# A change to a kernel

A Trainium2 kernel in raw Bass. Each change is traced through the code before it is run; then its result is given, and at the end why.

## The inputs

The reference program's inputs, by name, type and shape:

~~~text
x: float32 [64, 64, 128]
ctx_1024: float32 [64, 64, 128]
mask_BxS2_fk1: float32 [64, 64]
mask_BxS2_ik0: int32 [64, 64]
L0_xattn_Wq: float32 [128, 1024]
L0_xattn_Wk: float32 [128, 1024]
L0_xattn_Wv: float32 [128, 1024]
L0_xattn_Wo: float32 [1024, 128]
L0_ffn_rW1: float32 [128, 512]
L0_ffn_rb1: float32 [512]
L0_ffn_rW2: float32 [512, 512]
L0_ffn_rb2: float32 [512]
L0_ffn_rW3: float32 [512, 8]
L0_ffn_rb3: float32 [8]
L0_ffn_eW1: float32 [8, 128, 512]
L0_ffn_eb1: float32 [8, 512]
L0_ffn_eW2: float32 [8, 512, 128]
L0_ffn_eb2: float32 [8, 128]
L1_xattn_q_w: float32 [128, 128]
L1_xattn_q_b: float32 [128]
L1_xattn_k_w: float32 [128, 128]
L1_xattn_k_b: float32 [128]
L1_xattn_v_w: float32 [128, 128]
L1_xattn_v_b: float32 [128]
L1_ffn_kernel: bfloat16 [128, 128]
L1_ffn_input_scale: float32 [1]
L1_ffn_kernel_scale: float32 [1]
L1_ffn_bias: bfloat16 [128]
L2_xattn_Wq: float32 [128, 128]
L2_xattn_bq: float32 [128]
L2_xattn_Wk: float32 [128, 128]
L2_xattn_bk: float32 [128]
L2_xattn_Wv: float32 [128, 128]
L2_xattn_bv: float32 [128]
L2_xattn_Wo: float32 [128, 128]
L2_xattn_bo: float32 [128]
L2_ffn_router_w: float32 [8, 128]
L2_ffn_w1: float32 [8, 512, 128]
L2_ffn_b1: float32 [8, 512]
L2_ffn_w2: float32 [8, 128, 512]
L2_ffn_b2: float32 [8, 128]
L3_xattn_q_w: float32 [128, 128]
L3_xattn_q_b: float32 [128]
L3_xattn_k_w: float32 [128, 128]
L3_xattn_k_b: float32 [128]
L3_xattn_v_w: float32 [128, 128]
L3_xattn_v_b: float32 [128]
L3_xattn_o_w: float32 [128, 128]
L3_xattn_o_b: float32 [128]
L3_ffn_router_w: float32 [8, 128]
L3_ffn_experts_bias: float32 [8]
L3_ffn_w1: float32 [8, 128, 256]
L3_ffn_w3: float32 [8, 128, 256]
L3_ffn_w2: float32 [8, 256, 128]
L3_ffn_sw1: float32 [1, 128, 256]
L3_ffn_sw3: float32 [1, 128, 256]
L3_ffn_sw2: float32 [1, 256, 128]
~~~

## The kernel

This version passes the check below. Parts that the changes do not touch are left out, as marked.

~~~python
from contextlib import ExitStack
import numpy as np
import concourse.bass as bass
from concourse import mybir
F32 = mybir.dt.float32
F32R = mybir.dt.float32r
BF16 = mybir.dt.bfloat16
U32 = mybir.dt.uint32
I32 = mybir.dt.int32
ALU = mybir.AluOpType
ACT = mybir.ActivationFunctionType
AX = mybir.AxisListType.X
P = 128
# ... lines 14 to 22 left out
UTOK = UNIT * P
EXPERTS = 8
# ... lines 25 to 71 left out
    def inside(self, n):
        return self.i is not None or 0 <= self.off < n
# ... lines 74 to 79 left out
    first = (lag + unroll - 1) // unroll * unroll
# ... lines 81 to 90 left out
    at = u.at(k, c)
# ... lines 92 to 97 left out
        self.bank = [stack.enter_context(nc.psum_tensor(f"bank{n}", [P, 512], F32)) for n in range(8)]
# ... lines 99 to 128 left out
NEWTON_STEPS = 3
# ... lines 130 to 153 left out
def normalize(core, u, out, rstd, sem, k=1, c=0):
    at = u.at(k, c)
    one = slice(at, at + 1) if isinstance(at, int) else bass.ds(at, 1)
    ins = core.nc.vector.tensor_scalar(out, tile_of(core.x, u, k, c), core.mean[:, one], rstd[:, one],
                                       ALU.subtract, ALU.mult)
    if sem is not None:
        ins.then_inc(sem, 1)
def allocate(core, names, stack=None):
    for group in names:
        core.groups[group] = GROUPS[group]
        core.loaded[group] = core.sem("loaded_" + group)
        core.loads[group] = DMA_INC * len(GROUPS[group])
# ... lines 166 to 184 left out
QUARTERS = 4
def quarter_stats(core, dve, q):
    tiles = TILES // QUARTERS
    dve.wait_ge(core.loaded_x[q], DMA_INC)
    for t in range(q * tiles, (q + 1) * tiles):
        ins = core.nc.vector.bn_stats(core.stats[:, t], core.x[:, t])
# ... lines 191 to 193 left out
    core.loaded_x = [core.sem(f"loaded_x{q}") for q in range(QUARTERS)]
    tiles = TILES // QUARTERS
# ... lines 196 to 229 left out
        xhat = sb("xhat", [P, 2, P])
# ... lines 231 to 244 left out
        xhat_ready, xt_made, high_taken, low_taken = sem("xhat_ready"), sem("xt_made"), sem("high_taken"), sem("low_taken")
        q_made, q_taken, k_made, k_taken = sem("q_made"), sem("q_taken"), sem("k_made"), sem("k_taken")
        v_made, v_taken = sem("v_made"), sem("v_taken")
# ... lines 248 to 251 left out
        settled, tile_stats = sem("settled"), sem("tile_stats")
        s_bank, p_bank, t_bank, o_bank = core.bank[0:2], core.bank[2:4], core.bank[4:6], core.bank[6:8]
# ... lines 254 to 429 left out
                def project(bank, chunks, high, low, rows_high, rows_low, made):
                    for k, f in enumerate(chunks):
                        at, out = slice(f * P, f * P + P), bank[:, k * 2 * P:(k + 1) * 2 * P]
                        nc.tensor.matmul(out, high[:, at], rows_high[:], start=True, stop=False)
                        nc.tensor.matmul(out, low[:, at], rows_high[:], start=False, stop=False)
                        ins = nc.tensor.matmul(out, high[:, at], rows_low[:], start=False, stop=True)
                    ins.then_inc(made, 1)
# ... lines 437 to 520 left out
                            ins = nc.tensor.transpose(t_bank[0][:, t * P:(t + 1) * P], xhat[:, t], w["ident"][:])
# ... lines 522 to 526 left out
        core.nc.tensor.matmul(bank[:], core.w["route_lower"][:], moving, start=True, stop=True)
DUOS = TILES // 2
def duo_of(buffer, u):
    at = u.at(2, 0)
    span = slice(at, at + 2) if isinstance(at, int) else bass.ds(at, 2)
    return buffer[:, span, :]
def narrow_attention(core, name, over_keys, masked_keys, later=(), early=True):
# ... lines 534 to 546 left out
        xhat = [sb(f"xhat{n}", [P, 2, P]) for n in range(2)]
        x_t = sb("x_t", [P, 2 * P])
# ... lines 549 to 573 left out
        xhat_ready, xt_made, xt_taken = sem("xhat_ready"), sem("xt_made"), sem("xt_taken")
# ... lines 575 to 577 left out
        v_made, v_taken = sem("v_made"), sem("v_taken")
# ... lines 579 to 583 left out
        pt_bank = core.bank[4:6]
        p_bank = core.bank[6]
        h_bank = core.bank[7] if over_keys else core.bank[4]
# ... lines 587 to 705 left out
                def tops(u, banks):
                    for j in banks:
                        if j == 0:
                            dve.wait_ge(scored, u.at(1, 1))
                        nc.vector.tensor_reduce(top[:, j], s_bank[j][:].rearrange("p (n k) -> p n k", k=SEQ), AX, ALU.max
                                                ).then_inc(topped, 1)
# ... lines 712 to 888 left out
                        ins = nc.tensor.transpose(h_bank[:, t * P:(t + 1) * P], heads[:, t], w["ident"][:])
                    ins.then_inc(ht_made, 1)
                def x_back(u):
                    pe.wait_ge(xhat_ready, u.at(1, 1))
                    if u.past(2):
                        pe.wait_ge(v_taken, u.at(1, -1))
                    if u.past(1):
                        pe.wait_ge(qk_taken, u.at(2, 0))
                    for t in range(2):
                        ins = nc.tensor.transpose(p_bank[:, t * P:(t + 1) * P], xhat[u.parity][:, t], w["ident"][:])
                    ins.then_inc(xt_made, 1)
# ... lines 900 to 912 left out
                def outputs(u):
                    pe.wait_ge(ht_taken, u.at(1, 1))
                    if over_keys:
                        for t in range(2):
                            ins = nc.tensor.matmul(y_of(t), heads_t[:, t], w[name + "_wo"][:], start=True, stop=True)
                    else:
                        if u.past(1):
                            pe.wait_ge(added, u.at(1, 0))
                        terms = [(g, x) for g in range(2) for x in range(2)]
                        for t in range(2):
                            for n, (g, x) in enumerate(terms):
                                for b in range(2):
                                    ins = nc.tensor.matmul(y_bank[half(b), 256 + t * P:256 + (t + 1) * P],
                                                           heads_t[:, t, g, half(x)], rows_w[:, g, x, b],
                                                           start=(n == 0), stop=(n == len(terms) - 1))
                    ins.then_inc(made_y, 1)
                def project(u):
                    pe.wait_ge(xt_taken, u.at(1, 1))
                    pe.wait_ge(ctx_landed[u.off % 4], u.minus(u.off % 4).at(4, DMA_INC))
                    context = ctx[u.off % 4][:].rearrange(flat)
                    rows, cols = (x_t[:], context) if over_keys else (context, x_t[:])
                    nc.tensor.matmul(p_bank[:, 256:512], w[col_w][:], cols, start=True, stop=True)
                    nc.tensor.matmul(p_bank[:, 0:256], w[row_w][:], rows, start=True, stop=True).then_inc(projected, 1)
# ... lines 936 to 1017 left out
    at = u.at(UNIT, 0)
# ... lines 1019 to 1061 left out
        xt_made, xt_taken, made_y, y_cast = sem("xt_made"), sem("xt_taken"), sem("made_y"), sem("y_cast")
# ... lines 1063 to 1075 left out
                nc.vector.tensor_copy(ident_bf[:], w["ident"][:])
# ... lines 1077 to 1203 left out
BLOCKS = 2 * TILES + EXPERTS
# ... lines 1205 to 1209 left out
def sparse_experts(core, name, out=None):
# ... lines 1211 to 1222 left out
    with ExitStack() as stack:
# ... lines 1224 to 1226 left out
        xhat = [sb(f"xhat{n}", [P, UNIT, P]) for n in range(4)]
        logits_t = [sb(f"logits_t{n}", [P, P]) for n in range(2)]
        x_t = sb("x_t", [P, UNITS if gated else 2, UTOK])
        logits = sb("logits", [P, TILES, EXPERTS])
        match = sb("match", [P, TILES, EXPERTS])
        best = sb("best", [P, 2, TILES])
        first = sb("first", [P, TILES])
        one_hot = sb("one_hot", [P, 2, TILES, EXPERTS])
        chosen = sb("chosen", [P, TILES * EXPERTS], BF16)
        per_tile = sb("per_tile", [P, 2])
        before = sb("before", [P, 2, (TILES + 1) * EXPERTS], BF16)
# ... lines 1238 to 1241 left out
        ranks = sb("ranks", [P, TILES, EXPERTS])
        placed = sb("placed", [P, 2, TILES, EXPERTS])
# ... lines 1244 to 1254 left out
        dest, source = sb("dest", [P, BLOCKS], U32), sb("source", [P, BLOCKS], U32)
# ... lines 1256 to 1269 left out
        xt_made, xt_taken = sem("xt_made"), sem("xt_taken")
        lt_made, lt_taken, logits_made = sem("lt_made"), sem("lt_taken"), sem("logits_made")
        route, counted, ranked = sem("route"), sem("counted"), sem("ranked")
# ... lines 1273 to 1291 left out
        place = {b: n for n, (routed, b) in enumerate(order) if routed}
        items = lambda n: order[n] if 0 <= n < len(order) else None
        with nc.Block() as block:
# ... lines 1295 to 1334 left out
            def _(dve):
# ... lines 1336 to 1435 left out
                for n in range(len(order) + 2):
# ... lines 1437 to 1443 left out
                    if items(n - 2):
                        m = n - 2
                        routed, b = items(m)
# ... lines 1447 to 1481 left out
            def _(act):
                arrived(core, act, name, "route")
                def take_logits(u):
                    act.wait_ge(lt_made, u + 1)
                    if u >= 2:
                        act.wait_ge(logits_made, u - 1)
                    nc.scalar.copy(logits_t[u % 2][:], lt_bank[u % 2][:, 0:P]).then_inc(lt_taken, 1)
                for u in range(UNITS):
                    act.wait_ge(xt_made, u + 1)
                    if u >= 2 and not gated:
                        act.wait_ge(lt_made, u - 1)
                    nc.scalar.copy(x_t[:, u if gated else u % 2], core.bank[u % 2][:]).then_inc(xt_taken, 1)
# ... lines 1494 to 1505 left out
                def stage(b):
                    e = act.value_load(expert_of[0:1, b:b + 1], min_val=first_e, max_val=first_e + EXPERTS - 1)
                    if b >= STAGED:
                        act.wait_ge(y_taken, place[b - STAGED] + 1)
# ... lines 1510 to 1515 left out
                for n in range(len(order) + 1):
                    if items(n) and items(n)[0]:
                        b = items(n)[1]
                        act.wait_ge(turned, b + 1)
                        if b >= 2:
                            act.wait_ge(hid_made, place[b - 2] + 1)
                        nc.scalar.copy(xb_t[b % 2][:], turn_bank[b % 2][:, 0:P]).then_inc(turn_taken, 1)
                    if items(n - 1):
                        m = n - 1
                        routed, b = items(m)
# ... lines 1526 to 1549 left out
            def _(pe):
                arrived(core, pe, "ident", name, "route")
                def make_logits(u):
                    pe.wait_ge(xt_taken, u + 1)
                    if u >= 2:
                        pe.wait_ge(lt_taken, u - 1)
                    for t in range(UNIT):
                        ins = nc.tensor.matmul(lt_bank[u % 2][32 * t:32 * t + 32, 0:P], w[name + "_rw"][:],
                                               x_t[:, u if gated else u % 2, t * P:(t + 1) * P], start=True, stop=True)
                    ins.then_inc(lt_made, 1)
                def turn_logits(u):
                    pe.wait_ge(lt_taken, u + 1)
                    at = u % (UNITS // 2) * P
                    nc.tensor.transpose(logits_bank[2 * u // UNITS][:, at:at + P], logits_t[u % 2][:], w["ident"][:]).then_inc(logits_made, 1)
                for u in range(UNITS + 2):
                    if u < UNITS:
                        pe.wait_ge(xhat_ready, u + 1)
                        if u >= 2:
                            pe.wait_ge(xt_taken, u - 1)
                        for t in range(UNIT):
                            ins = nc.tensor.transpose(core.bank[u % 2][:, t * P:(t + 1) * P], xhat[u % 4][:, t], w["ident"][:])
                        ins.then_inc(xt_made, 1)
# ... lines 1572 to 1578 left out
                    ins = nc.tensor.matmul(rank_bank[:, 300 + c:301 + c], chosen[:, c * P:(c + 1) * P], w["route_ones"][:, 0:1],
                                           start=True, stop=True)
# ... lines 1581 to 1584 left out
                    nc.tensor.matmul(rank_bank[:, at], w["route_ones"][:], before[:, c, at], start=(c == 0), stop=False)
                nc.tensor.matmul(rank_bank[:, at], w["route_lower"][:], chosen[:], start=False, stop=True)
                at = slice(rank_cols, rank_cols + EXPERTS)
                for c in range(2):
                    ins = nc.tensor.matmul(rank_bank[:, at], w["route_ones"][:], before[:, c, at], start=(c == 0), stop=(c == 1))
                ins.then_inc(ranked, 1)
# ... lines 1591 to 1601 left out
                for n in range(len(order) + 2):
                    if items(n) and items(n)[0]:
# ... lines 1604 to 1607 left out
                        nc.tensor.transpose(turn_bank[b % 2][:, 0:P], x_rows[b % GATHERS][:], w["ident"][:]).then_inc(turned, 1)
                    if items(n - 1):
                        m = n - 1
                        routed, b = items(m)
# ... lines 1612 to 1624 left out
                    if items(n - 2):
                        m = n - 2
                        routed, b = items(m)
# ... lines 1628 to 1637 left out
QUAD = 4
# ... lines 1639 to 1641 left out
class Dispatch:
    def __init__(self, core, stack):
        sb = lambda n, shape, dt=F32: core.sb("moe3_" + n, shape, dt, stack)
        self.xhat = sb("xhat", [P, TILES, ROW])
        self.x_t = sb("x_t", [P, UNITS, UTOK])
        self.logits = [sb(f"logits{n}", [P, QUAD, EXPERTS]) for n in range(2)]
        self.match = sb("match", [P, QUAD, EXPERTS])
        self.best = sb("best", [P, 2, QUAD])
        self.first = sb("first", [P, QUAD])
        self.one_hot = [sb(f"one_hot{n}", [P, 2, QUAD, EXPERTS]) for n in range(2)]
        self.chosen = [sb(f"chosen{n}", [P, QUAD, EXPERTS], BF16) for n in range(2)]
        self.tally = sb("tally", [P, EXPERTS])
        self.seen = [sb(f"seen{n}", [P, EXPERTS], BF16) for n in range(2)]
        self.ranks = sb("ranks", [P, QUAD, EXPERTS])
        self.placed = sb("placed", [P, 2, QUAD, EXPERTS])
# ... lines 1657 to 1661 left out
        self.sent = [core.sem(f"moe3_sent{n}") for n in range(QUAD)]
        self.bumped = core.sem("moe3_bumped")
    def send(self, core, pool, g, k, after):
        nc = core.nc
        tiles = slice(QUAD * g, QUAD * g + QUAD)
        pool.wait_ge(self.slotted, g + 1)
        if k == 1:
            for t in range(QUAD):
                pool.wait_ge(self.sent[t], after * DMA_INC)
            nc.gpsimd.tensor_copy(self.xhat[:, tiles, P].bitcast(U32), core.w["route_dest"][:, 1, tiles]).then_inc(self.bumped, 1)
# ... lines 1672 to 1677 left out
def dispatching_attention(core, d):
# ... lines 1679 to 1684 left out
    with ExitStack() as stack:
# ... lines 1686 to 1689 left out
        xhat = [sb(f"xhat{n}", [P, 2, P]) for n in range(2)]
        x_t = sb("x_t", [P, 2 * P])
# ... lines 1692 to 1705 left out
        xhat_ready, xt_made, xt_taken = sem("xhat_ready"), sem("xt_made"), sem("xt_taken")
        projected, qk_taken, spread = sem("projected"), sem("qk_taken"), sem("spread")
        scored, topped, shifted, exped = sem("scored"), sem("topped"), sem("shifted"), sem("exped")
        v_made, v_taken = sem("v_made"), sem("v_taken")
# ... lines 1710 to 1714 left out
        quad_normed, row_ready, rt_made, rt_taken = sem("quad_normed"), sem("row_ready"), sem("rt_made"), sem("rt_taken")
        logits_made, logits_taken = sem("logits_made"), sem("logits_taken")
        chosen_made, ranked, rank_taken, seen_made = sem("chosen_made"), sem("ranked"), sem("rank_taken"), sem("seen_made")
# ... lines 1718 to 1724 stand in the diff
            @block.sync
            def _(sp):
# ... lines 1727 to 1731 left out
            def _(pool):
# ... lines 1733 to 1740 left out
                nc.gpsimd.memset(d.xhat[:, :, P:ROW], 0.0).then_inc(filled, 1)
                arrived(core, pool, "const", "dispatch")
                pool.wait_ge(filled, 1)
                nc.gpsimd.tensor_copy(d.xhat[:, :, P].bitcast(U32), w["route_dest"][:, 0]).then_inc(d.bumped, 1)
# ... lines 1745 to 1747 left out
                for s in range(STEPS_ALL):
# ... lines 1749 to 1756 left out
                    if inside(c):
                        if c >= 2:
# ... lines 1759 to 1766 stand in the diff
            @block.vector
            def _(dve):
# ... lines 1769 to 1775 left out
                def settled():
                    dve.wait_ge(pick_link, picks[0])
                def norm_part(g, part):
                    tiles = slice(QUAD * g, QUAD * g + QUAD)
# ... lines 1780 to 1808 left out
                    else:
                        nc.vector.scalar_tensor_tensor(d.shift[:, tiles], mean, -1.0, rstd, ALU.mult, ALU.mult).then_inc(quad_normed, 1)
                NORM_PARTS = 7 + 3 * NEWTON_STEPS
                def norm_parts(g, first, last):
                    if g in range(QUADS):
                        for part in range(first, last):
                            norm_part(g, part)
                def choose_part(g, part):
                    logits, one_hot = d.logits[g % 2], d.one_hot[g % 2]
# ... lines 1818 to 1820 left out
                    if part == 0 or part == 6:
                        if part == 0:
                            dve.wait_ge(logits_taken, 2 * g + 2)
# ... lines 1824 to 1834 left out
                    elif part == 5:
                        mark(nc.vector.scalar_tensor_tensor(logits[:], one_hot[:, 0], MASKED, logits[:], ALU.mult, ALU.add))
                    else:
                        nc.vector.tensor_tensor(d.apart[:, QUAD * g:QUAD * g + QUAD], d.best[:, 1], d.best[:, 0], ALU.subtract)
                        if g >= 2:
                            dve.wait_ge(ranked, g - 1)
                        nc.vector.tensor_tensor(d.chosen[g % 2][:], one_hot[:, 0], one_hot[:, 1], ALU.add).then_inc(chosen_made, 1)
                CHOOSE_PARTS = 12
                def choose_parts(g, first, last):
# ... lines 1844 to 1857 stand in the diff
                    dve.wait_ge(chosen_made, g + 1)
                    settled()
                    mark(nc.vector.tensor_reduce(d.tally[:], d.chosen[g % 2][:].rearrange("p t e -> p e t"), AX, ALU.add))
                    settled()
                    dve.wait_ge(seen_made, g + 1)
# ... lines 1863 to 1874 stand in the diff
                    settled()
                    mark(nc.vector.tensor_reduce(d.pos[:].rearrange("p k t -> p (k t)"), d.placed[:].rearrange("p k t e -> p (k t) e"),
                                                 AX, ALU.add))
                    settled()
                    nc.vector.tensor_copy(d.slot[:, :, QUAD * g:QUAD * g + QUAD], d.pos[:]).then_inc(d.slotted, 1)
                norm_scale(core, dve, FIRST_HALF)
                def shifts(tiles):
                    nc.vector.scalar_tensor_tensor(shift[:, tiles], core.mean[:, tiles], -1.0, core.rstd[:, tiles],
# ... lines 1883 to 1889 left out
                nc.vector.memset(d.seen[0][:], 0.0).then_inc(seen_made, 1)
                def tops(u, banks):
                    for j in banks:
                        if j == 0:
                            dve.wait_ge(scored, u + 1)
                        nc.vector.tensor_reduce(top[:, j], s_bank[j][:].rearrange("p (n k) -> p n k", k=SEQ), AX, ALU.max
                                                ).then_inc(topped, 1)
# ... lines 1897 to 1904 left out
                        ins.then_inc(shifted, 1)
                for s in range(STEPS_ALL):
# ... lines 1907 to 1967 stand in the diff
                arrived(core, act, name)
                act.wait_ge(norm_ready, 1)
                def row(u):
                    act.wait_ge(quad_normed, u // 2 + 1)
                    for t in range(2 * u, 2 * u + 2):
                        ins = nc.scalar.activation(d.xhat[:, t, 0:P], core.x[:, t], ACT.Identity, bias=d.shift[:, t:t + 1],
                                                   scale=core.rstd[:, t:t + 1])
                    ins.then_inc(row_ready, 1)
# ... lines 1976 to 1994 stand in the diff
                            if n == 0 and c >= 1:
                                act.wait_ge(headed, 2 * c - 1 + t)
                            nc.scalar.copy(probs_t[t][:, 4 * n:4 * n + 4].rearrange("p f q -> p (f q)"), pt_bank[n][:]
                                           ).then_inc(pt_taken, 1)
# ... lines 1999 to 2006 stand in the diff
                        nc.scalar.activation(col_t[p % 2][:], p_bank[:, 256:512], ACT.Identity, bias=w["attn3_bk"][:, 0:1]).then_inc(qk_taken, 1)
                        nc.scalar.activation(row_t[p % 2][:].rearrange(flat), p_bank[:, 0:256], ACT.Identity, bias=w["attn3_bq"][:, 0:1]
                                             ).then_inc(qk_taken, 1)
                    if inside(s):
                        if s >= 2:
                            act.wait_ge(xt_made, s - 1)
                        for t in range(2):
                            at = 2 * s + t
                            ins = nc.scalar.activation(xhat[s % 2][:, t], core.x[:, at], ACT.Identity, bias=shift[:, at:at + 1],
# ... lines 2016 to 2019 left out
                    if inside(b):
# ... lines 2021 to 2025 left out
                        for h2 in range(2):
                            rows = slice(SEQ * h2, SEQ * h2 + SEQ)
                            ins = nc.scalar.copy(v_bd[b % 2][rows, :, :, :, h2, 0:hd].rearrange("p t b f d -> p (t b f) d"),
                                                 p_bank[rows, 0:256].rearrange("p (n d) -> p n d", d=hd))
# ... lines 2030 to 2038 stand in the diff
                            part = probs[b % 2][:, t].rearrange("p h k -> p (h k)")
                            nc.scalar.activation(part, part, ACT.Exp, scale=scale).then_inc(exped, 1)
                row(14)
                row(15)
                take_rows(13, 14, 2)
            @block.tensor
            def _(pe):
                arrived(core, pe, "ident", name, "moe3", "route")
# ... lines 2047 to 2060 left out
                    ins.then_inc(scored, 1)
                def heads_back(u):
                    pe.wait_ge(normed, u + 1)
# ... lines 2064 to 2079 stand in the diff
                def probs_back(u, t):
                    pe.wait_ge(exped, 2 * u + 1 + t)
                    for n in range(2):
# ... lines 2083 to 2085 left out
                            pe.wait_ge(pt_taken, 4 * u - 1 + n)
                        for g in range(4):
                            f = 4 * n + g
                            ins = nc.tensor.transpose(pt_bank[n][:, g * P:g * P + P],
                                                      probs[u % 2][:, t, 2 * f:2 * f + 2].rearrange("p h k -> p (h k)"), w["ident"][:])
                        ins.then_inc(pt_made, 1)
                def outputs(u):
                    pe.wait_ge(ht_taken, u + 1)
                    for t in range(2):
                        ins = nc.tensor.matmul(y_of(t), heads_t[:, t], w["attn3_wo"][:], start=True, stop=True)
                    ins.then_inc(made_y, 1)
                def project(u):
                    pe.wait_ge(xt_taken, u + 1)
                    pe.wait_ge(ctx_landed[u % 4], (u // 4 + 1) * DMA_INC)
                    nc.tensor.matmul(p_bank[:, 256:512], w["attn3_wk"][:], ctx[u % 4][:].rearrange(flat), start=True, stop=True)
                    nc.tensor.matmul(p_bank[:, 0:256], w["attn3_wq"][:], x_t[:], start=True, stop=True).then_inc(projected, 1)
                def values(u):
# ... lines 2103 to 2110 stand in the diff
                                at = (2 * t + b) * SEQ
                                ins = nc.tensor.matmul(p_bank[half(h2), at:at + SEQ], ctx[u % 4][:, t, half(b)],
                                                       w["attn3_wv"][:, half(h2)], start=True, stop=True)
                    ins.then_inc(v_made, 1)
                def attend(u, t):
                    if t == 0:
                        pe.wait_ge(v_taken, u + 1)
                        if u >= 1:
                            pe.wait_ge(added, u)
                    for n in range(2):
                        pe.wait_ge(pt_taken, 4 * u + 2 * t + n + 1)
                        for g in range(4):
                            f = 4 * n + g
                            for b in range(2):
                                at = (t * PAIRS + f) * 2 * (hd + 1)
# ... lines 2126 to 2184 stand in the diff
                    if s == 2:
# ... lines 2186 to 2201 stand in the diff
    nc, w = core.nc, core.w
    name = "moe3"
# ... lines 2204 to 2210 left out
    with ExitStack() as stack:
# ... lines 2212 to 2244 left out
        place = {b: n for n, (routed, b) in enumerate(order) if routed}
        items = lambda n: order[n] if 0 <= n < len(order) else None
        with nc.Block() as block:
# ... lines 2248 to 2271 left out
            def _(pool):
# ... lines 2273 to 2276 left out
                for b in range(BLOCKS):
                    pool.wait_ge(landed[b % LOADS], (b // LOADS + 1) * DMA_INC)
                    pool.wait_ge(y_taken, place[b] + 1)
# ... lines 2280 to 2283 left out
            def _(dve):
# ... lines 2285 to 2290 left out
                def finish(m):
                    routed, b = items(m)
# ... lines 2293 to 2345 left out
            def _(act):
                nc.scalar.activation(lean[:], d.apart[:], ACT.Tanh, scale=0.5).then_inc(leaned, 1)
                def stage(b):
                    e = act.value_load(known_at[0:1, 0, b:b + 1], min_val=first_e, max_val=first_e + EXPERTS - 1)
                    if b >= STAGED:
                        act.wait_ge(y_taken, place[b - STAGED] + 1)
                    nc.scalar.copy(staged[b % STAGED][:], w["moe3_pack"][:, bass.ds(e, 1), :].rearrange("p a c -> p (a c)")
                                   ).then_inc(staged_w, 1)
                for n in range(len(order) + 1):
                    if items(n) and items(n)[0]:
                        b = items(n)[1]
                        act.wait_ge(turned, b + 1)
                        if b >= 2:
                            act.wait_ge(hid_made, place[b - 2] + 1)
                        nc.scalar.copy(xb_t[b % 2][:], turn_bank[b % 2][:, 0:P]).then_inc(turn_taken, 1)
# ... lines 2361 to 2381 left out
            def _(pe):
                nc.tensor.matmul(count_bank[:, 0:EXPERTS], w["route_ones"][:], d.seen[QUADS % 2][:], start=True, stop=True).then_inc(counted, 1)
# ... lines 2384 to 2386 left out
                        ins = nc.tensor.matmul(spell_bank[0:1, k * P:(k + 1) * P], place_of[:, k:k + 1], w["ident"][:], start=True, stop=True)
                    ins.then_inc(spelled, 1)
                for n in range(len(order) + 2):
                    if items(n) and items(n)[0]:
# ... lines 2391 to 2396 left out
                        nc.tensor.transpose(turn_bank[b % 2][:, 0:P], x_rows[b % LOADS][:, 0:P], w["ident"][:]).then_inc(turned, 1)
                    if items(n - 1):
                        m = n - 1
                        routed, b = items(m)
# ... lines 2401 to 2415 left out
                    if items(n - 2):
                        m = n - 2
                        routed, b = items(m)
# ... lines 2419 to 2429 left out
        self.ring, self.at = ring, {}
# ... lines 2431 to 2452 left out
    def add(self, name, key, count, first=0):
# ... lines 2454 to 2470 left out
def capacity_experts(core):
# ... lines 2472 to 2476 left out
    with ExitStack() as stack:
        sb = lambda n, shape, dt=F32: core.sb(f"moe0_{n}", shape, dt, stack)
        sem = lambda n: core.stage_sem(f"moe0_{n}")
        xhat = [sb(f"xhat{n}", [P, UNIT, P]) for n in range(3)]
# ... lines 2481 to 2491 left out
        chosen = sb("chosen", [P, UNIT, EXPERTS])
# ... lines 2493 to 2507 left out
        lt_made, lt_taken, logits_made = sem("lt_made"), sem("lt_taken"), sem("logits_made")
        route, squashed, placed = sem("route"), sem("squashed"), sem("placed")
        outs_made, outs_taken, unit_stats_made = sem("outs_made"), sem("outs_taken"), sem("unit_stats_made")
        settled = sem("settled")
# ... lines 2512 to 2514 left out
        with nc.Block() as block:
# ... lines 2516 to 2536 left out
            def _(dve):
# ... lines 2538 to 2556 left out
                def outputs(pair):
                    g, e = 2 * pair // EXPERTS, 2 * pair % EXPERTS
                    dve.wait_ge(outs_made, pair + 1)
                    if g >= 2 and e == 0:
                        last = GROUP * (g - 1) - 1
                        dve.wait_ge(made[uses.bank("output", last, 1)], uses.past("output", last, 1))
                    nc.vector.tensor_tensor(
                        slots_y[g % 2][:, :, e:e + 2].rearrange("p t e s -> p e t s"),
                        out_banks[pair % 2][:, 0:2 * GCOLS].rearrange("p (e t s) -> p e t s", e=2, s=SLOTS),
                        w["moe0_b2"][:, e:e + 2].unsqueeze(2).unsqueeze(2).to_broadcast([P, 2, GROUP * UNIT, SLOTS]),
                        ALU.add).then_inc(outs_taken, 1)
# ... lines 2568 to 2575 left out
                def choose(u):
                    logits = small[:, 0:UNIT * EXPERTS].rearrange("p (t e) -> p t e", t=UNIT)
# ... lines 2578 to 2776 left out
                            ins = nc.tensor.transpose(t_bank[:, t * P:t * P + P], xhat[s % 3][:, t], w["ident"][:])
# ... lines 2778 to 2814 left out
                        nc.tensor.matmul(small[:, 0:UNIT * EXPERTS], w["earlier"][:], chosen[:].rearrange("p t e -> p (t e)"),
                                         start=True, stop=True).then_inc(placed, 1)
# ... lines 2817 to 2858 left out
        core = Core(nc, stack, args)
        small = ["const", "attn1", "moe_const", "route", "dispatch", "fp8", "attn2", "attn3"]
        allocate(core, ["ident"] + small)
        core.rows, core.cleared = nc.dram_tensor("moe3_rows", (SLOT_SPACE, ROW), F32).ap(), core.sem("moe3_cleared")
# ... lines 2863 to 2930 left out
    earlier = (token[:, None] // SEQ == token[None, :] // SEQ) & (token[:, None] < token[None, :])
# ... lines 2932 to 2987 left out
~~~

## The check

Each version is built for the chip and then run in the instruction-level simulator with its race detector on. The run must end, and the outputs must be finite and agree with the reference within bounds. A version can fail by a data race, a semaphore race, a deadlock, NaN or inf, wrong values, a read of memory that it has not written, or a refusal by the build. The simulator fills memory that was never written with NaN and refuses most reads of bytes that still belong to an earlier tile.

## Change 1, to the kernel above

~~~diff
--- before.py
+++ after.py
@@ -1718,7 +1718,9 @@
         s_bank, pt_bank, p_bank, h_bank = core.bank[0:4], core.bank[4:6], core.bank[6], core.bank[7]
         y_of = lambda t: h_bank[:, 256 + t * P:256 + (t + 1) * P]
         row_of = lambda v: v.rearrange("p (t e) -> p t e", e=EXPERTS)
-        rank_of = row_of(p_bank[:, 64:64 + QUAD * EXPERTS])
+        LOGITS_AT, RANKS_AT = 288, 320
+        small_bank = lambda late: pt_bank[0] if late else h_bank
+        rank_of = lambda late: row_of(small_bank(late)[:, RANKS_AT:RANKS_AT + QUAD * EXPERTS])
         inside = lambda u: 0 <= u < DUOS
         pair = lambda buffer, u: buffer[:, 2 * u:2 * u + 2]
         with nc.Block() as block:
@@ -1759,8 +1761,8 @@
                             pool.wait_ge(added, c - 1)
                         nc.gpsimd.tensor_tensor(based[c % 2][:], pair(core.x, c), constant[:].unsqueeze(1).to_broadcast([P, 2, P]),
                                                 ALU.add).then_inc(based_ready, 1)
-                    if s >= 9 and (s - 9) // 2 < 5:
-                        g, k = (s - 9) // 2, (s - 9) % 2
+                    if s >= 10:
+                        g, k = (s - 10) // 2, s % 2
                         d.send(core, pool, g, k, 2 * g + 1)
                 d.send(core, pool, 5, 0, None)
                 d.send(core, pool, 5, 1, 11)
@@ -1844,14 +1846,12 @@
                     if g in range(QUADS):
                         for part in range(first, last):
                             choose_part(g, part)
-                def take_logits(n, tiles, at, ranks_made=0):
+                def take_logits(n, tiles, at, late):
                     dve.wait_ge(logits_made, n + 1)
-                    if ranks_made >= 1:
-                        dve.wait_ge(ranked, ranks_made)
                     g, t = at // QUAD, at % QUAD
                     if g >= 2:
                         dve.wait_ge(chosen_made, g - 1)
-                    nc.vector.tensor_tensor(d.logits[g % 2][:, t:t + tiles], row_of(p_bank[:, 0:tiles * EXPERTS]),
+                    nc.vector.tensor_tensor(d.logits[g % 2][:, t:t + tiles], row_of(small_bank(late)[:, LOGITS_AT:LOGITS_AT + tiles * EXPERTS]),
                                             w["moe3_rb"][:].unsqueeze(1).to_broadcast([P, tiles, EXPERTS]), ALU.add
                                             ).then_inc(logits_taken, tiles // 2)
                 def tally(g):
@@ -1863,12 +1863,13 @@
                     if g >= 1:
                         dve.wait_ge(ranked, g)
                     nc.vector.tensor_tensor(d.seen[(g + 1) % 2][:], d.seen[g % 2][:], d.tally[:], ALU.add).then_inc(seen_made, 1)
+                def take_ranks(g, late):
+                    dve.wait_ge(ranked, g + 1)
+                    settled()
+                    nc.vector.tensor_tensor(d.ranks[:], rank_of(late), w["route_region"][:].unsqueeze(1).to_broadcast([P, QUAD, EXPERTS]),
+                                            ALU.add).then_inc(rank_taken, 1)
                 def place(g):
                     one_hot = d.one_hot[g % 2]
-                    dve.wait_ge(ranked, g + 1)
-                    settled()
-                    nc.vector.tensor_tensor(d.ranks[:], rank_of, w["route_region"][:].unsqueeze(1).to_broadcast([P, QUAD, EXPERTS]),
-                                            ALU.add).then_inc(rank_taken, 1)
                     dve.wait_ge(rank_taken, g + 1)
                     mark(nc.vector.tensor_tensor(d.placed[:], one_hot[:], d.ranks[:].unsqueeze(1).to_broadcast([P, 2, QUAD, EXPERTS]),
                                                  ALU.mult))
@@ -1907,61 +1908,81 @@
                     f, b = s - 4, s - 2
                     norming = (s - 5) // 2 if s % 2 == 1 else None
                     spilled = (s - 6) // 2 if s % 2 == 0 else None
-                    choosing = (s - 8) // 2 if s % 2 == 0 else 6 if s == 19 else None
+                    choosing = (s - 9) // 2 if s % 2 == 1 else None
                     if inside(f):
                         pv = h_bank[:, 0:2 * HEADS * (hd + 1)].rearrange("p (n d) -> p n d", d=hd + 1)
                         dve.wait_ge(headed, 2 * f + 2)
+                        if s >= 8:
+                            dve.wait_ge(logits_made, s - 7)
+                            if s >= 10:
+                                dve.wait_ge(ranked, (s - 8) // 2)
+                            take_logits(s - 8, 2, 2 * (s - 8), False)
+                            if s >= 10 and s % 2 == 0:
+                                take_ranks((s - 10) // 2, False)
                         nc.vector.reciprocal(inverse[:], pv[:, :, hd]).then_inc(inverted, 1)
                         dve.wait_ge(inverted, f + 1)
                         nc.vector.tensor_tensor(
                             heads[:].rearrange("p t (h d) -> p (t h) d", d=hd), pv[:, :, 0:hd],
                             inverse[:].unsqueeze(2).to_broadcast([P, 2 * HEADS, hd]), ALU.mult).then_inc(normed, 1)
-                    norm_parts(spilled, 11, 13)
+                    if s >= 10 and s % 2 == 0:
+                        place((s - 10) // 2)
+                    choose_parts(choosing, 0, 1)
+                    norm_parts(spilled, 7, 9)
                     if inside(b):
                         tops(b, (0,))
-                    norm_parts(spilled, 13, 14)
+                    choose_parts(choosing, 1, 3)
+                    norm_parts(spilled, 9, 11)
                     if inside(b):
                         tops(b, (1,))
-                    norm_parts(spilled, 14, 15)
-                    norm_parts(spilled, 15, NORM_PARTS)
-                    if 0 <= s - 7 < 12:
-                        take_logits(s - 7, 2, 2 * (s - 7), max(s - 7, 0) // 2)
-                    if s == 19:
-                        take_logits(12, 4, 24, 6)
-                    if s >= 9 and s % 2 == 1:
-                        place((s - 9) // 2)
-                    choose_parts(choosing, 0, 1)
+                    choose_parts(choosing, 3, 5)
+                    norm_parts(spilled, 11, 13)
                     if inside(f):
                         dve.wait_ge(made_y, f + 1)
                         dve.wait_ge(based_ready, f + 1)
                         nc.vector.tensor_tensor(pair(core.x, f).rearrange(flat), h_bank[:, 256:512], based[f % 2][:].rearrange(flat),
                                                 ALU.add).then_inc(added, 1)
-                        choose_parts(choosing, 1, 2)
+                        choose_parts(choosing, 5, 6)
+                        norm_parts(spilled, 13, 14)
                         dve.wait_ge(added, f + 1)
                         nc.vector.bn_stats(core.stats[:, 2 * f], core.x[:, 2 * f])
                         nc.vector.bn_stats(core.stats[:, 2 * f + 1], core.x[:, 2 * f + 1]).then_inc(duo_stats_made, 1)
                     else:
-                        choose_parts(choosing, 1, 2)
+                        choose_parts(choosing, 5, 6)
+                        norm_parts(spilled, 13, 14)
+                    choose_parts(choosing, 6, 7)
+                    norm_parts(spilled, 14, 15)
+                    if inside(b):
+                        tops(b, (2,))
+                    choose_parts(choosing, 7, 9)
+                    norm_parts(spilled, 15, NORM_PARTS)
                     norm_parts(norming, 0, 1)
-                    choose_parts(choosing, 2, 3)
-                    for j in (2, 3):
-                        if inside(b):
-                            tops(b, (j,))
-                        norm_parts(norming, 2 * j - 3, 2 * j - 1)
-                        choose_parts(choosing, 2 * j - 1, 2 * j + 1)
+                    if inside(b):
+                        tops(b, (3,))
+                    choose_parts(choosing, 9, 11)
+                    norm_parts(norming, 1, 2)
                     for j in range(4):
                         if inside(b):
                             shift_down(b, j)
+                        if j == 0:
+                            choose_parts(choosing, 11, 12)
                         if j < 3:
-                            norm_parts(norming, 5 + 2 * j, 7 + 2 * j)
-                            choose_parts(choosing, (7, 9, 11)[j], (9, 11, 12)[j])
+                            norm_parts(norming, 2 + j, 3 + j)
+                    norm_parts(norming, 5, 7)
                     if choosing in range(QUADS):
                         tally(choosing)
-                norm_parts(7, 11, NORM_PARTS)
+                norm_parts(7, 7, NORM_PARTS)
+                dve.wait_ge(ranked, 6)
+                take_logits(12, 4, 24, True)
+                take_ranks(5, True)
+                place(5)
+                choose_parts(6, 0, CHOOSE_PARTS)
+                tally(6)
+                take_ranks(6, True)
                 place(6)
-                take_logits(13, 4, 28)
+                take_logits(13, 4, 28, True)
                 choose_parts(7, 0, CHOOSE_PARTS)
                 tally(7)
+                take_ranks(7, True)
                 place(7)
             @block.scalar
             def _(act):
@@ -1976,19 +1997,17 @@
                 def take_rows(n, first, count):
                     act.wait_ge(rt_made, n + 1)
                     at = first % 2 * 2 * P
-                    source = p_bank[:, 256:512] if count == 1 else p_bank[:]
-                    nc.scalar.copy(d.x_t[:, first // 2, at:at + 2 * P * count], source).then_inc(rt_taken, 1)
+                    nc.scalar.copy(d.x_t[:, first // 2, at:at + 2 * P * count], pt_bank[1][:, 0:2 * P * count]).then_inc(rt_taken, 1)
                 for s in range(STEPS_ALL):
                     f, c, b, p = s - 4, s - 3, s - 2, s - 1
                     if s == 3:
                         act.wait_ge(norm_ready, 2)
-                    if 0 <= s - 7 < 12:
-                        take_rows(s - 7, s - 7, 1)
-                    if s == 19:
-                        take_rows(12, 12, 2)
                     if inside(f):
                         act.wait_ge(ht_made, f + 1)
                         nc.scalar.copy(heads_t[:].rearrange(flat), h_bank[:, 0:256]).then_inc(ht_taken, 1)
+                    if inside(p):
+                        act.wait_ge(xt_made, p + 1)
+                        nc.scalar.copy(x_t[:], p_bank[:, 0:256]).then_inc(xt_taken, 1)
                     def take_probs(t):
                         for n in range(2):
                             act.wait_ge(pt_made, 4 * c + 2 * t + n + 1)
@@ -1999,8 +2018,6 @@
                     if inside(c):
                         take_probs(0)
                     if inside(p):
-                        act.wait_ge(xt_made, p + 1)
-                        nc.scalar.copy(x_t[:], p_bank[:, 0:256]).then_inc(xt_taken, 1)
                         act.wait_ge(projected, p + 1)
                         if p >= 2:
                             act.wait_ge(scored, p - 1)
@@ -2030,9 +2047,11 @@
                         ins.then_inc(v_taken, 1)
                     if 0 <= s - 6 < 12:
                         row(s - 6)
+                        take_rows(s - 6, s - 6, 1)
                     if s == 18:
                         row(12)
                         row(13)
+                        take_rows(12, 12, 2)
                     if inside(b):
                         act.wait_ge(shifted, b + 1)
                         for t in range(2):
@@ -2064,16 +2083,12 @@
                     for t in range(2):
                         ins = nc.tensor.transpose(h_bank[:, t * P:(t + 1) * P], heads[:, t], w["ident"][:])
                     ins.then_inc(ht_made, 1)
-                def x_back(u, routed, placed):
+                def x_back(u):
                     pe.wait_ge(xhat_ready, u + 1)
                     if u >= 2:
                         pe.wait_ge(v_taken, u - 1)
                     if u >= 1:
                         pe.wait_ge(qk_taken, 2 * u)
-                    if routed >= 1:
-                        pe.wait_ge(logits_taken, routed)
-                    if placed >= 1:
-                        pe.wait_ge(rank_taken, placed)
                     for t in range(2):
                         ins = nc.tensor.transpose(p_bank[:, t * P:(t + 1) * P], xhat[u % 2][:, t], w["ident"][:])
                     ins.then_inc(xt_made, 1)
@@ -2103,8 +2118,6 @@
                     pe.wait_ge(qk_taken, min(2 * u + 4, 2 * DUOS))
                     if u == DUOS - 1:
                         pe.wait_ge(v_taken, u)
-                        pe.wait_ge(logits_taken, 11)
-                        pe.wait_ge(rank_taken, 5)
                     for t in range(2):
                         for b in range(2):
                             for h2 in range(2):
@@ -2126,59 +2139,45 @@
                                 ins = nc.tensor.matmul(h_bank[half(b), at:at + 2 * (hd + 1)], probs_t[t][:, f, half(b)],
                                                        v_bd[u % 2][:, t, b, f].rearrange("p h d -> p (h d)"), start=True, stop=True)
                     ins.then_inc(headed, 1)
-                def rows_back(u, at, routed, placed, values_taken):
+                def rows_back(u, at):
                     pe.wait_ge(row_ready, u + 1)
-                    pe.wait_ge(v_taken, values_taken)
-                    if routed >= 1:
-                        pe.wait_ge(logits_taken, routed)
-                    if placed >= 1:
-                        pe.wait_ge(rank_taken, placed)
                     for t in range(2):
-                        ins = nc.tensor.transpose(p_bank[:, at + t * P:at + t * P + P], d.xhat[:, 2 * u + t, 0:P], w["ident"][:])
+                        ins = nc.tensor.transpose(pt_bank[1][:, at + t * P:at + t * P + P], d.xhat[:, 2 * u + t, 0:P], w["ident"][:])
                     return ins
-                def make_logits(n, first, count):
+                def make_logits(n, first, count, late):
                     pe.wait_ge(rt_taken, n + 1)
                     for t in range(2 * count):
-                        at = first % 2 * 2 * P + t * P
-                        ins = nc.tensor.matmul(p_bank[:, t * EXPERTS:(t + 1) * EXPERTS], d.x_t[:, first // 2, at:at + P],
+                        at, to = first % 2 * 2 * P + t * P, LOGITS_AT + t * EXPERTS
+                        ins = nc.tensor.matmul(small_bank(late)[:, to:to + EXPERTS], d.x_t[:, first // 2, at:at + P],
                                                w["moe3_rw"][:, 0:EXPERTS], start=True, stop=True)
                     ins.then_inc(logits_made, 1)
-                def rank(g):
+                def rank(g, late):
                     pe.wait_ge(chosen_made, g + 1)
                     pe.wait_ge(seen_made, g + 1)
-                    chosen, seen = d.chosen[g % 2], d.seen[g % 2]
-                    nc.tensor.matmul(rank_of, w["route_lower"][:], chosen[:], start=True, stop=False)
+                    chosen, seen, out = d.chosen[g % 2], d.seen[g % 2], rank_of(late)
+                    nc.tensor.matmul(out, w["route_lower"][:], chosen[:], start=True, stop=False)
                     for t in range(1, QUAD):
-                        nc.tensor.matmul(rank_of[:, t:QUAD], w["route_ones"][:], chosen[:, 0:QUAD - t], start=False, stop=False)
-                    nc.tensor.matmul(rank_of, w["route_ones"][:], seen[:].unsqueeze(1).to_broadcast([P, QUAD, EXPERTS]),
+                        nc.tensor.matmul(out[:, t:QUAD], w["route_ones"][:], chosen[:, 0:QUAD - t], start=False, stop=False)
+                    nc.tensor.matmul(out, w["route_ones"][:], seen[:].unsqueeze(1).to_broadcast([P, QUAD, EXPERTS]),
                                      start=False, stop=True).then_inc(ranked, 1)
                 for s in range(STEPS_ALL):
                     f, c, b, p = s - 4, s - 3, s - 2, s - 1
-                    routed = min(max(s - 6, 0), 12)
-                    placed = max((s - 7) // 2, 0)
                     if inside(b):
                         scores(b)
                     if inside(f):
                         heads_back(f)
+                    if inside(p):
+                        x_back(p)
                     if inside(c):
                         probs_back(c, 0)
-                    if 0 <= s - 7 < 12:
-                        make_logits(s - 7, s - 7, 1)
-                    if s == 19:
-                        make_logits(12, 12, 2)
-                    if s >= 9 and s % 2 == 1:
-                        rank((s - 9) // 2)
                     if inside(f):
                         outputs(f)
                     if inside(p):
-                        x_back(p, routed, placed)
+                        project(p)
                     if s == 1:
                         keep_warm(core, s_bank[3], 4)
                     if inside(c):
                         attend(c, 0)
-                    if inside(p):
-                        project(p)
-                    if inside(c):
                         probs_back(c, 1)
                     if inside(b):
                         values(b)
@@ -2186,16 +2185,26 @@
                         keep_warm(core, core.bank[5], 4)
                     if inside(c):
                         attend(c, 1)
+                    if 0 <= s - 7 < 12:
+                        make_logits(s - 7, s - 7, 1, False)
+                    if s >= 9 and s % 2 == 1 and s < 19:
+                        rank((s - 9) // 2, False)
                     if 0 <= s - 6 < 12:
-                        rows_back(s - 6, 256, routed, placed, min(s - 1, DUOS)).then_inc(rt_made, 1)
+                        rows_back(s - 6, 0).then_inc(rt_made, 1)
                     if s == 18:
-                        rows_back(12, 0, routed, placed, DUOS)
-                        rows_back(13, 256, routed, placed, DUOS).then_inc(rt_made, 1)
-                rank(6)
-                rows_back(14, 0, 14, 7, DUOS)
-                rows_back(15, 256, 14, 7, DUOS).then_inc(rt_made, 1)
-                make_logits(13, 14, 2)
-                rank(7)
+                        rows_back(12, 0)
+                        rows_back(13, 256).then_inc(rt_made, 1)
+                make_logits(12, 12, 2, True)
+                rank(5, True)
+                rows_back(14, 0)
+                rows_back(15, 256).then_inc(rt_made, 1)
+                pe.wait_ge(logits_taken, 14)
+                pe.wait_ge(rank_taken, 6)
+                rank(6, True)
+                pe.wait_ge(rank_taken, 7)
+                make_logits(13, 14, 2, True)
+                pe.wait_ge(logits_taken, 16)
+                rank(7, True)
 SHARED_FIRST = 16
 LOADS = 16
 def dispatched_experts(core, d, out):
~~~

### Trace

1. Hunks in order.
 - Names: `rank_of` moves from `p_bank` 64.. to `small_bank(late)`, columns 320..351. Logits go to column 288. `small_bank` is `h_bank` in the loop and `pt_bank[0]` late.
 - Pool: `d.send` starts at s=10 with k=s%2.
 - DVE: `take_logits` loses its `ranked` wait, `take_ranks` is split from `place`, and choose/norm parts are redistributed.
 - ACT: `take_rows` reads `pt_bank[1]` after `row`, and the `x_t` copy moves before `take_probs(0)`.
 - PE: `x_back` and `project` move earlier and lose the routed/placed waits, as does `values`. `rows_back` writes `pt_bank[1]`, `make_logits` and `rank` move to the step's end, and a new tail follows.

2. Sizes. The probability copies use f=0..7, so PAIRS=8, HEADS=16, hd=8. `pv` is then 2·16·9 = 288 columns, 0..287. Loop logits take 288..303, late ones (4 tiles) 288..319, ranks 320..351. All are disjoint and inside 512. `y_of` covers 256..511 and overlaps all of these, so time must separate them. The printed tail indices imply QUADS=8, DUOS=16 and a last step of 19; the line that sets STEPS_ALL is left out.

3. Does `make_logits` in `h_bank` hit DVE reading y? At PE step s it follows `attend(c,0)`, with c=s-3, which waits `added >= s-3`. That is f+1 at f=s-4, so y of this step has been read. The last call is s=18, c=15, still inside. DVE next reads `h_bank` at step s+1.

4. Does DVE at step s read `h_bank` while PE still writes logits or ranks of step s-1? It waits `headed 2f+2`, then `logits_made s-7`, then `ranked (s-8)//2`.
 - s=8: logits_made 1, from `make_logits(0)` at PE step 7. No rank exists yet.
 - s=10: logits_made 3, ranked 1. `rank(0)` ran at step 9.
 - s=11: ranked 1, and step 10 had no rank.
 - s=19: logits_made 12, ranked 5. `rank(4)` ran at step 17.
 Every PE write of the preceding step is therefore complete before the first read.

5. Does PE overwrite before those reads end? `heads_back(f)` waits `normed f+1`, and the incrementing instruction is issued after `take_logits` and `take_ranks` on DVE. The Trainium skill's PSUM page calls the VectorE queue strict FIFO; the existing paired `bn_stats` with one increment relies on the same completion order. `outputs(f)` additionally waits `ht_taken`, after ACT's read. Bank `h_bank` is handed PE to DVE to PE to ACT to PE to DVE with a wait at each turn.

6. Accumulation in `h_bank`. `rank` has `start=True` over all 32 columns, then adds with `start=False`, with no other matmul between. `attend`, `make_logits` and `outputs` are single start/stop matmuls. As the skill's PSUM page says, a first matmul clears bits and not data, so finished `pv` columns survive the later start.

7. `pt_bank[1]` for rows. `rows_back(s-6,0)` follows `attend(c,1)`, whose `pt_taken 4u+2t+n+1` reaches 4u+4, so ACT has finished the probabilities. The reverse direction has no explicit `rt_taken` wait in `probs_back`. At step s+1 it waits `exped 2(s-2)+1`, and that Exp is issued on ACT at step s after `take_rows(s-6)`. At s=6: the copy of row pair 0, then Exp for b=4 raises exped to 9, and `probs_back(4,0)` at s=7 waits 9. Ordered by ACT's FIFO. At s=18 the double rows fill 0..511; `probs_back` has no s=19 call. The tail's `rows_back(14,0)` follows `make_logits(12,...)`, which waits rt_taken 13.

8. ACT/PE cycle? At step s ACT's `row(s-6)` waits quad_normed. At s=6 g=0 had parts 0..6 at s=5, and parts 7..15 run at s=6 before `tops(b,(3,))`. PE's `rows_back` waits that row, after `rank` in odd steps. `rank(0)` at s=9 waits chosen_made 1, produced by DVE at s=9 behind `shift_down(b,0)`. DVE needs made_y and scored of this step, both earlier on PE, and printed lines show no need for the Exp of this step. Waits inside `shift_down` are left out. No cycle appears.

9. `p_bank` after the move. `x_back(p)` waits `v_taken u-1`; at s=3 that is 1, the values of b=0 from s=2. It also waits `qk_taken 2u`, all prior projections. `project(p)` waits xt_taken p+1, whose ACT copy now precedes `take_probs(0)`, so PE's project before `attend(c,0)` is served. ACT then waits projected p+1, ahead of PE's `attend`. `values(b)` waits qk_taken 2s = 2p+2. At u=15 the clamp gives 32 plus v_taken 15. Logits and ranks no longer live there, so the removed waits guard nothing.

10. Parts coverage. Choose: 0-1, 1-3, 3-5, 5-6, 6-7, 7-9, 9-11, 11-12, all once. Norming: 0-1, 1-2, 2-3, 3-4, 4-5, 5-7. Spilled: 7-9, 9-11, 11-13, 13-14, 14-15, 15-end. Choosing g runs at s=2g+9 and part 0 waits logits_taken 2g+2; after `take_logits(s-8)` the count is s-7=2g+2. At s=19 g=5: 12.

11. `take_ranks` and `place`. `settled()` before writing `d.ranks` covers the prior marked multiply. `place` waits rank_taken g+1, and its inner `settled()` covers `d.placed` reuse. `one_hot[g%2]` is read at s=2g+10 and rewritten at 2g+13. `d.logits` reuse waits chosen_made g-1. In the tail, place(5) precedes choose(6) and place(6) precedes choose(7).

12. Tail by hand.
 - PE: logits 12 (rt_taken 13), rank 5 (chosen_made 6, seen_made 6), rows 14 and 15 in the other bank.
 - DVE: norm 7 end, ranked 6, take logits (count 14), ranks (6), choose and tally 6.
 - PE: waits 14 and 6, then rank 6 with seen_made 7. DVE takes it to 7.
 - PE: logits 13 after rank_taken 7. DVE raises logits_taken to 16; PE runs rank 7.
 `pt_bank[0]` never has both engines. ACT's `row(14)` needs quad_normed 8, raised before DVE's first tail wait, so no deadlock.

13. Pool. s=10..19 gives g=0..4, k=0,1. slotted g+1 comes from DVE step 2g+10. k=1 waits 2g+1 sends per semaphore, and exactly (g,0) brings that count. Based tiles for DVE step s were issued at Pool step s-1, before that step's send. Tail sends 5 keep count 11. The remaining sends and the rest of the body of `send` are left out.

14. Weighing: no fault followed from the printed lines. The riskiest access is `probs_back` writing `pt_bank[1]` after `take_rows`, closed by `pe.wait_ge(exped, 2 * u + 1 + t)` with ACT order; next is `h_bank` sharing, closed by the `logits_made`/`ranked` waits and `normed`. Residual doubt is the hidden waits in `shift_down` and `norm_part`. The forecast is a pass.

Verdict before the run: it passes the check (chance of passing: 85 in 100).

### Result

The version passed the check. It also gave the right result on a Trainium2 chip.

## Why change 1 passed

A near version failed with a data race:

~~~text
PsumBankConflict: PSUM bank conflict (core 0): PE WRITE(bank7) and the earlier DVE READ(bank7) both use PSUM bank 7, partitions 0-31, and nothing orders them: the earlier instruction is DVE instruction #2000 and engine PE is only synchronized with DVE instructions through #1999.
Prior Instruction I-16764 : DVE TensorTensor wait:S[attn3_logits_made]>=1 out=[dt.float32@moe3_logits0_set:[[32, 128], [1, 16]]] in=[dt.float32@bank7_set+288:[[512, 128], [1, 16]], dt.float32@moe3_rb_sb_set:[[8, 128], [0, 2], [1, 8]]] op=AluOpType.add  update:S[attn3_logits_taken]++1
[cut]
~~~

From that version to this one (the hunks that bear on the fault; one other is left out):

~~~diff
--- before.py
+++ after.py
@@ -1864,10 +1864,11 @@
                         dve.wait_ge(ranked, g)
                     nc.vector.tensor_tensor(d.seen[(g + 1) % 2][:], d.seen[g % 2][:], d.tally[:], ALU.add).then_inc(seen_made, 1)
-                def place(g, late):
-                    one_hot = d.one_hot[g % 2]
+                def take_ranks(g, late):
                     dve.wait_ge(ranked, g + 1)
                     settled()
                     nc.vector.tensor_tensor(d.ranks[:], rank_of(late), w["route_region"][:].unsqueeze(1).to_broadcast([P, QUAD, EXPERTS]),
                                             ALU.add).then_inc(rank_taken, 1)
+                def place(g):
+                    one_hot = d.one_hot[g % 2]
                     dve.wait_ge(rank_taken, g + 1)
                     mark(nc.vector.tensor_tensor(d.placed[:], one_hot[:], d.ranks[:].unsqueeze(1).to_broadcast([P, 2, QUAD, EXPERTS]),
@@ -1914,6 +1915,9 @@
                         if s >= 8:
                             dve.wait_ge(logits_made, s - 7)
-                        if s >= 10:
-                            dve.wait_ge(ranked, (s - 8) // 2)
+                            if s >= 10:
+                                dve.wait_ge(ranked, (s - 8) // 2)
+                            take_logits(s - 8, 2, 2 * (s - 8), False)
+                            if s >= 10 and s % 2 == 0:
+                                take_ranks((s - 10) // 2, False)
                         nc.vector.reciprocal(inverse[:], pv[:, :, hd]).then_inc(inverted, 1)
                         dve.wait_ge(inverted, f + 1)
@@ -1921,8 +1925,6 @@
                             heads[:].rearrange("p t (h d) -> p (t h) d", d=hd), pv[:, :, 0:hd],
                             inverse[:].unsqueeze(2).to_broadcast([P, 2 * HEADS, hd]), ALU.mult).then_inc(normed, 1)
-                    if s >= 8:
-                        take_logits(s - 8, 2, 2 * (s - 8), False)
                     if s >= 10 and s % 2 == 0:
-                        place((s - 10) // 2, False)
+                        place((s - 10) // 2)
                     choose_parts(choosing, 0, 1)
                     norm_parts(spilled, 7, 9)
@@ -2100,10 +2105,6 @@
                                                       probs[u % 2][:, t, 2 * f:2 * f + 2].rearrange("p h k -> p (h k)"), w["ident"][:])
                         ins.then_inc(pt_made, 1)
-                def outputs(u, routed, placed):
+                def outputs(u):
                     pe.wait_ge(ht_taken, u + 1)
-                    if routed >= 1:
-                        pe.wait_ge(logits_taken, routed)
-                    if placed >= 1:
-                        pe.wait_ge(rank_taken, placed)
                     for t in range(2):
                         ins = nc.tensor.matmul(y_of(t), heads_t[:, t], w["attn3_wo"][:], start=True, stop=True)
@@ -2171,5 +2172,5 @@
                         probs_back(c, 0)
                     if inside(f):
-                        outputs(f, max(s - 7, 0), max((s - 8) // 2, 0))
+                        outputs(f)
                     if inside(p):
                         project(p)
~~~

The easiest place to break is bank 7 (`h_bank`). In one step DVE reads it for `pv`, logits and ranks, and PE then writes it in `heads_back`, which waits only for `normed`.

This version issues `take_logits(s - 8, 2, 2 * (s - 8), False)` and `take_ranks((s - 10) // 2, False)` before `reciprocal` and the multiply that increments `normed`. By DVE's in-order queue, `pe.wait_ge(normed, u + 1)` therefore covers those reads too.

The near version issued the logits read right after the `normed` multiply. Its message names DVE #2000, the add from `bank7_set+288` waiting `attn3_logits_made` >= 1 (s=8, f=4), with PE ordered only through #1999. That is the `normed` multiply by position. The message does not name the PE write. It is likely a transpose in `heads_back(4)`, into columns 0..255. The near version's `logits_taken` and `rank_taken` waits stood in `outputs`, after those transposes. `place` read ranks equally late; splitting out `take_ranks` moves that read as well.

The deciding rule comes from the message and the PSUM page: two engines collide by bank and quadrant, so disjoint columns do not separate them. In the other direction, `logits_made` and `ranked` are waited for before DVE's first read. The near version on a chip: not run.

The trace in hindsight. The forecast was right. Step 5 decided it: it sees that `normed` is incremented after `take_logits` and `take_ranks`, the order the near version lacked; step 4 closes the other direction. Recounted: s=8 gives `logits_made` 1, s=19 gives 12 and `ranked` 5, `exped` 9 for `probs_back(4,0)`, and tail counts 14, 6, 7, 16. One phrase is false: step 1 says that `project` loses the routed/placed waits, but only `x_back` and `values` among those three had them, and `project` is only moved. Nothing later in the trace rests on it. Step 14 ranks `pt_bank[1]` above `h_bank`, while the near version failed in `h_bank`; both were closed.

Step 8 leaves the waits in `shift_down` open, and step 13 rests on left-out lines for Pool's `c` and the rest of the body of `send`. The pass settles the step 14 doubt about hidden waits in `shift_down` and `norm_part`.

To carry over. When small results move into a PSUM bank that another engine writes next, check that what the next writer waits for covers every read of that bank and quadrant, at any column: an increment on the read itself, or on a later compute instruction of the same engine, does. A wait placed before a later write to the bank does not cover the first one.
